# A change to a kernel

A Trainium2 kernel in raw Bass for eight cores. Each change is traced through the code before it is run; then its result is given, and at the end why.

## The inputs

The reference program's inputs, by name, type and shape, before any split over the cores:

~~~text
L0_attn_x: float32 [2, 1024, 128]
L0_attn_W_qkv: float32 [128, 384]
L0_attn_b_qkv: float32 [384]
L0_attn_W_proj: float32 [128, 128]
L0_attn_b_proj: float32 [128]
L0_ffn_gate_w: float32 [128, 16]
L0_ffn_gate_b: float32 [16]
L0_ffn_shared_wg: float32 [128, 64]
L0_ffn_shared_wu: float32 [128, 64]
L0_ffn_shared_wd: float32 [64, 128]
L0_ffn_experts_wg: float32 [16, 128, 64]
L0_ffn_experts_wu: float32 [16, 128, 64]
L0_ffn_experts_wd: float32 [16, 64, 128]
~~~

## The kernel

This version passes the check below. Parts that the changes do not touch are left out, as marked.

~~~python
from contextlib import ExitStack
import numpy as np
from concourse import mybir
F32 = mybir.dt.float32
F32R = mybir.dt.float32r
BF16 = mybir.dt.bfloat16
ALU = mybir.AluOpType
ACT = mybir.ActivationFunctionType
AX_X = mybir.AxisListType.X
CORES = 8
P = 128
B, T, C = 2, 1024, 128
H = 16
DH = C // H
E = 16
I = 64
NCH = E // 2
N = NCH + 1
EPS = 1e-5
SHARING = CORES // B
OWN = T // SHARING
NT = T // P
NI = OWN // P
SLAB = 512
NS = T // SLAB
TPS = SLAB // P
BANK = 512
# ... lines 28 to 39 stand in the diff
def slopes():
    start = 2.0 ** (-(2.0 ** -(np.log2(H) - 3)))
    return np.array([start * start ** i for i in range(H)], np.float32)
# ... lines 43 to 51 left out
def key_columns(core):
    pos = order_of(core)
    at = np.concatenate([pos[:SLAB], pos[:OWN], pos[SLAB:]])
# ... lines 55 to 57 left out
def key_column(p, s, i):
    if p == 1:
        return AGAIN + OWN + s * P
    return (AGAIN if s < NI and i == 0 else 0) + s * P
def positions(core):
    sl = slopes().astype(np.float64)
    pos = order_of(core)
    first = pos[:OWN].min()
# ... lines 66 to 82 stand in the diff
    d = np.abs(np.arange(P)[:, None] - np.arange(P)[None, :])
    table = -0.5 * sl[None, :, None] * d[:, None, :]
    sel = np.zeros((SEL, NCH, 2, I), bf)
# ... lines 86 to 93 left out
EARLY = {"identity": P, "gate_w": E, "gate_b": E}
# ... lines 95 to 97 left out
def lay_out(w):
    early = {"identity": np.eye(P, dtype=np.float32), "gate_w": w["gate_w"], "gate_b": np.tile(w["gate_b"], (P, 1))}
    late = {
        "w_q": w["W_qkv"][:, :C], "w_k": w["W_qkv"][:, C:2 * C], "w_v": w["W_qkv"][:, 2 * C:], "w_proj": w["W_proj"],
        "b_q": np.tile(w["b_qkv"][:C], (P, 1)), "b_k": w["b_qkv"][C:2 * C].reshape(C, 1),
        "b_v": np.tile(w["b_qkv"][2 * C:], (P, 1)), "b_proj": np.tile(w["b_proj"], (P, 1)),
# ... lines 104 to 114 left out
def columns(array, widths):
    views, at = [], 0
# ... lines 117 to 125 left out
DEPTH2 = 4
RING = 4
HID = 3
# ... lines 129 to 137 stand in the diff
    with ExitStack() as ctx:
        def sem(name):
            return ctx.enter_context(nc.semaphore(name))
        def sb(name, cols, dt=F32):
            return ctx.enter_context(nc.sbuf_tensor(name, [P, cols], dt))[:, :]
# ... lines 143 to 146 left out
        ident, gate_w, gate_b = columns(early, EARLY)
# ... lines 148 to 167 left out
        silu = [silu_all[:, k * SLAB:(k + 1) * SLAB] for k in range(HID)]
        hid = [hid_all[:, k * SLAB:(k + 1) * SLAB] for k in range(HID)]
        gated = [sb(f"gated{k}", SLAB) for k in range(2)]
        hid_parts = [[sb(f"hidden_{k}{c}", SLAB, F32R) for c in range(RING)] for k in ("high", "low")]
# ... lines 172 to 191 stand in the diff
        recip = sb("recip", NI * NG * GH).rearrange("p (g i j) -> p g i j", g=NG, i=NI)
        junk = silu_all[:, 0:2 * SLAB].rearrange("p (n t) -> p n t", n=2)
        y_sb = gated[0].rearrange("p (n t) -> p n t", n=2)
        y_first = hid_all[:, 0:NG * NI * GH * DV].rearrange("p (g i j k) -> p g i j k", g=NG, i=NI, j=GH)
# ... lines 196 to 200 left out
        ps = ctx.enter_context(nc.psum_tensor("psum", [P, 8 * BANK], F32))
        bank = [ps[:, b * BANK:(b + 1) * BANK] for b in range(8)]
        gate_ps, up_ps, wt_ps, aux_ps, shared_ps, out_ps = bank[0:2], bank[2:4], bank[4], bank[5], bank[6], bank[7]
        tile_ps, score_ps, acc_ps = bank[0:2], bank[2:4], (bank[4], bank[7])
        yt_ps, mx_ps = aux_ps[:, 0:NI * GH * JW], bank[6][:, 0:OWN]
# ... lines 206 to 208 left out
        early_s, late_s, select_s, ident_bf_s = sem("early"), sem("late"), sem("select"), sem("identity_bf_in")
        raw_s = [sem(f"raw_weights_{k}") for k in range(4)]
        rows_init_s, zeros_s = sem("rows_init"), sem("zeros")
# ... lines 212 to 216 left out
        v_zeros_s, v_more_zeros_s, v_ones_s = sem("v_zeros"), sem("v_more_zeros"), sem("v_ones")
        class Norm:
            def __init__(self, nth, nth_low, tile, tiles, bank_, turned, turned_low, loaded=None):
                self.nth, self.nth_low, self.tile, self.tiles, self.loaded = nth, nth_low, tile, tiles, loaded
                cols = slice(tiles.start * P, tiles.stop * P)
# ... lines 222 to 226 left out
        class Ffn:
            def __init__(self, name, ns, width, norms):
# ... lines 229 to 231 left out
                (self.logits_s, self.z_s, self.tanh_s, self.link_s, self.chosen_s, self.split_s, self.parts_s,
                 self.wt_ps_s, self.wt_s, self.gate_s, self.silu_s, self.up_s, self.gated_s, self.w_s, self.hid_s,
                 self.high_s, self.low_s, self.down_s, self.sum_s, self.turned_s, self.half_s, self.x_s) = (
                    sem(f"{name}_{k}") for k in (
# ... lines 236 to 240 left out
        norm1 = [Norm(s, s, s * TPS, tiles_of(s), (aux_ps, out_ps)[s], xT[0], xT[1], x_in_s[s]) for s in range(NS)]
        norm2 = [Norm(NS + s, None, NT + s * TPS, tiles_of(s), aux_ps, xT2, None) for s in range(NS)]
        norm3 = Norm(2 * NS, NS, 2 * NT, range(NI), aux_ps, xT[0], xT[1])
# ... lines 244 to 257 stand in the diff
        x_bias_s, proj_turned_s, proj_yt_s, proj_s, x_proj_s = (
            sem("x_bias"), sem("proj_turned"), sem("proj_yT"), sem("proj"), sem("x_proj"))
        store_s = sem("store")
        def piece(raw, w, at, size, rows=P):
            return raw, w[0][0:rows, at:at + size], w[1][0:rows, at:at + size]
        PIECES = [piece(raw_gu[:, 0:GU_FIRST], w_gu, 0, GU_FIRST), piece(raw_sd, w_dn, NCH * C, C, I),
                  piece(raw_dn, w_dn, 0, NCH * C), piece(raw_gu[:, GU_FIRST:], w_gu, GU_FIRST, GU - GU_FIRST)]
# ... lines 265 to 272 stand in the diff
            return up_ps[e % 2] if F is ffn1 else bank[e % DEPTH2][:, OWN:2 * OWN]
        def weights_of(F, e):
            return wt_ps if F is ffn1 else (wt_ps, aux_ps)[e % 2][:, 0:OWN]
# ... lines 276 to 289 left out
        def split_hidden(eng, F, n, done):
            rows = rows_of(n % N)
            eng.wait_ge(F.high_s, n + 1)
            eng.tensor_tensor(hid_parts[1][n % RING][rows, 0:F.width], hid[n % HID][rows, 0:F.width],
                              hid_parts[0][n % RING][rows, 0:F.width].bitcast(F32), ALU.subtract).then_inc(done, 1)
        with nc.Block() as block:
            @block.sync
            def _(sp):
                def load_decay(g):
                    at = g % DECAYS * GH
# ... lines 300 to 318 stand in the diff
                sp.dma_start(raw_gu[:, 0:GU_FIRST], d["gate_up"][:, 0:GU_FIRST]).then_inc(raw_s[0], 16)
                sp.dma_start(ident_bf, d["identity_bf"]).then_inc(ident_bf_s, 16)
                sp.dma_start(select[0:SEL], d["select"]).then_inc(select_s, 16)
                sp.dma_start(raw_sd, d["shared_down"]).then_inc(raw_s[1], 16)
                sp.dma_start(raw_dn, d["down"]).then_inc(raw_s[2], 16)
                sp.dma_start(raw_gu[:, GU_FIRST:], d["gate_up"][:, GU_FIRST:]).then_inc(raw_s[3], 16)
# ... lines 325 to 331 stand in the diff
                    load_decay(g)
                for g in range(NG):
                    load_group(0, g)
                for g in range(NG):
                    load_group(1, g)
                    if g < DECAYS:
                        sp.wait_ge(tile_free_s, (g + 1) * SLABS_TILES)
# ... lines 339 to 343 left out
            def _(pool):
# ... lines 345 to 360 left out
                def split_query():
                    q = q_all.rearrange("p (t c) -> p t c", c=COPIES)
                    pool.wait_ge(q_full_s, 1)
                    pool.wait_ge(rows_init_s, 32)
                    pool.tensor_copy(q[:, :, 0:3:2].bitcast(F32R),
                                     q_full.unsqueeze(2).to_broadcast([P, OWN, 2])).then_inc(q_high_s, 1)
                    pool.wait_ge(q_high_s, 1)
# ... lines 368 to 382 stand in the diff
                    pool.tensor_copy(high.bitcast(F32R), tops).then_inc(top_link_s, 1)
                    pool.wait_ge(top_link_s, G + 1)
                    pool.tensor_tensor(low, tops, high, ALU.subtract).then_inc(top_parts_s, 1)
# ... lines 386 to 396 stand in the diff
                    pool.memset(decay_all[:, n * quarter:(n + 1) * quarter], 0.0).then_inc(zeros_s, 1)
                def scale_first(g):
# ... lines 399 to 413 left out
                                   ALU.subtract).then_inc(gate_low_s, 1)
                inverse_deviation(norm1[1])
# ... lines 416 to 422 stand in the diff
                for n in range(NS * N - 1):
                    if n == 12:
                        inverse_deviation(norm2[0])
                        minus_mean(0)
                    split_hidden(pool, ffn1, n, ffn1.low_s)
                    if n == 4:
                        pool.wait_ge(v_zeros_s, 1)
                        pool.wait_ge(v_more_zeros_s, 1)
                        pool.memset(v_heads[:, :, :, DH:DV], 1.0).then_inc(v_ones_s, 1)
                    if n == 5:
                        pool.wait_ge(late_s, 16)
                        pool.tensor_scalar(b_q, b_q, SCALE, None, ALU.mult)
                        pool.tensor_scalar(w_q, w_q, SCALE, None, ALU.mult).then_inc(scaled_q_s, 1)
                    if n == 15:
# ... lines 437 to 462 stand in the diff
                        delta(G + 1 - NG)
                inverse_deviation(norm3)
                for n in range(N - 1):
                    split_hidden(pool, ffn2, n, ffn2.low_s)
            @block.scalar
            def _(act):
# ... lines 469 to 475 left out
                def normalise(s):
                    L = norm2[s]
# ... lines 478 to 489 left out
                def silu_of(F, n):
                    s, c = divmod(n, N)
                    rows = rows_of(c)
# ... lines 493 to 500 left out
                def hidden_high(F, n):
                    rows = rows_of(n % N)
# ... lines 503 to 505 left out
                    act.activation(hid_parts[0][n % RING][rows, 0:F.width], hid[n % HID][rows, 0:F.width],
                                   ACT.Copy).then_inc(F.high_s, 1)
                def sum_out(F, s):
                    act.wait_ge(F.down_s, (s + 1) * N)
                    if s > 0:
                        act.wait_ge(F.turned_s, s)
                    act.activation(out_sb[:, 0:F.width], out_ps[:, 0:F.width], ACT.Copy).then_inc(F.sum_s, 1)
                def keys_high(s):
                    act.wait_ge(k_ps_s, s + 1)
                    if s > 0:
# ... lines 516 to 535 stand in the diff
                        act.wait_ge(y_turned_s, G - 1)
                    act.activation(y_sb[:, G % 2], acc_ps[G % 2][:, 0:OWN], ACT.Copy).then_inc(y_s, 1)
                def factors(g):
                    act.wait_ge(delta_s, g + 1)
                    b = slice(g * SLABS_TILES, (g + 1) * SLABS_TILES)
                    act.activation(factor[:, b], factor[:, b], ACT.Exp).then_inc(factor_s, 1)
# ... lines 542 to 556 left out
                for n in range(NS * N):
# ... lines 558 to 565 left out
                    if n == 14:
                        turned(norm2[0])
# ... lines 568 to 575 stand in the diff
                maxima(0)
                keys_high(1)
# ... lines 578 to 586 stand in the diff
                sums(LAST - 1)
                act.activation(small[:, 1:2], small[:, 0:1], ACT.Silu)
                act.wait_ge(proj_turned_s, 1)
                act.activation(yT, gate_ps[0][:, 0:OWN], ACT.Copy).then_inc(proj_yt_s, 1)
# ... lines 591 to 601 left out
            def _(dve):
                def moments(L):
                    tile_stats(L)
                    mean_var(L)
                def tile_stats(L):
                    if L.loaded is not None:
                        dve.wait_ge(L.loaded, 16)
                    for n in L.tiles:
                        ins = dve.bn_stats(stats[:, 6 * n:6 * (n + 1)], x[:, n])
                    ins.then_inc(stats_s, 1)
                def mean_var(L):
                    dve.wait_ge(stats_s, L.nth + 1)
                    for n in L.tiles:
                        ins = dve.bn_aggr(mv[:, n], stats[:, 6 * n:6 * (n + 1)])
# ... lines 616 to 631 left out
                def route(F, s):
# ... lines 633 to 636 left out
                    for n in range(t.start, t.stop):
                        ins = dve.max(top8[:, n], sig[:, n, 0:E])
# ... lines 639 to 657 left out
                def hidden_of(F, n):
                    s, c = divmod(n, N)
                    rows, e = rows_of(c), n - s - 1
                    to = hid[n % HID][rows, 0:F.width]
# ... lines 662 to 679 left out
                def update(F, s):
                    dve.wait_ge(F.half_s, s + 1)
                    dve.wait_ge(F.turned_s, s + 1)
                    t = F.tiles[s]
                    dve.tensor_tensor(x[:, t], shared_ps[:, 0:F.width].rearrange("p (n c) -> p n c", n=F.tps), x[:, t],
                                      ALU.add).then_inc(F.x_s, 1)
                def keys_low(s):
                    high, low = k_parts
                    dve.wait_ge(k_high_s, s + 1)
                    dve.scalar_tensor_tensor(low, aux_ps, b_k, high, ALU.add,
                                             ALU.subtract).then_inc(k_low_s, 1)
                def query():
                    dve.wait_ge(q_ps_s, 1)
                    dve.wait_ge(scaled_q_s, 1)
# ... lines 694 to 703 stand in the diff
                    dve.tensor_tensor(
                        v_heads[:, s * TPS:(s + 1) * TPS, :, 0:DH],
                        aux_ps.rearrange("p (t h k) -> p t h k", t=TPS, h=H),
                        b_v.rearrange("p (h k) -> p h k", h=H).unsqueeze(1).to_broadcast([P, TPS, H, DH]),
                        ALU.add).then_inc(v_done_s, 1)
                def tile(b):
                    G, r = divmod(b, SLABS_TILES)
                    p, g = divmod(G, NG)
                    j, i = divmod(r, NI)
                    dve.wait_ge(tile_s, b + 1)
                    if p == 1:
                        dve.tensor_reduce(top[:, b:b + 1], tile_ps[b % 2], AX_X, ALU.max).then_inc(tile_free_s, 1)
                        return
                    if r == 0:
                        dve.wait_ge(decay_s[g % DECAYS], 16 * (g // DECAYS + 1))
                    if b >= 2:
                        dve.wait_ge(tile_free_s, b - 1)
# ... lines 721 to 731 stand in the diff
                    turned_ = yt_ps.rearrange("p (i j k) -> p i j k", i=NI, j=GH)[:, :, :, 0:DV]
                    if p == 0:
# ... lines 734 to 736 left out
                    dve.tensor_tensor(y_both[:, g % 2], turned_, y_first[:, g], ALU.add).then_inc(y_read_s, 1)
                    dve.wait_ge(y_read_s, G + 1)
                    dve.reciprocal(recip[:, g], y_both[:, g % 2, :, :, DH]).then_inc(recip_s, 1)
                    dve.wait_ge(recip_s, g + 1)
                    dve.tensor_tensor(
# ... lines 742 to 748 stand in the diff
                for L in norm1:
                    normalise(L)
# ... lines 751 to 761 left out
                for n in range(NS * N):
# ... lines 763 to 768 left out
                    if n == 11:
                        update(ffn1, 0)
                        dve.wait_ge(ffn1.x_s, 1)
                        moments(norm2[0])
                    if n == 15:
# ... lines 774 to 795 stand in the diff
                        dve.tensor_tensor(xs, xs, b_proj.unsqueeze(1).to_broadcast([P, NI, C]),
                                          ALU.add).then_inc(x_bias_s, 1)
                for G in range(LAST - 3, LAST):
# ... lines 799 to 801 left out
                dve.tensor_tensor(x[:, 0:NI], gate_ps[1][:, 0:OWN].rearrange("p (n c) -> p n c", n=NI), x[:, 0:NI],
                                  ALU.add).then_inc(x_proj_s, 1)
# ... lines 804 to 821 left out
            def _(pe):
                def turn(L):
                    for k, n in enumerate(L.tiles):
                        pe.wait_ge(xn_s, L.tile + k + 1)
                        ins = pe.transpose(L.ps[:, k * P:(k + 1) * P], x_n[:, n], ident)
                    ins.then_inc(xn_ps_s, 1)
                def logits(F, s):
                    pe.wait_ge(xt_low_s, F.norms[s].nth_low + 1)
                    to = logits_of(F, s)
                    for k in range(F.tps):
                        cols = slice((s * F.tps + k) * P, (s * F.tps + k + 1) * P)
                        pe.matmul(to[:, k].rearrange("p w e -> p (w e)"), xT[0][:, cols], w_gate, start=True,
                                  stop=False, skip_group_check=True)
                        ins = pe.matmul(to[:, k, 0], xT[1][:, cols], w_gate[:, 0:E], start=False, stop=True,
                                        skip_group_check=True)
                    ins.then_inc(F.logits_s, 1)
                def turn_weights(F, s):
# ... lines 839 to 841 left out
                    for n in range(F.tiles[s].start, F.tiles[s].stop):
                        ins = pe.transpose(aux_ps[0:3 * E].bitcast(BF16)[:, n * P:(n + 1) * P],
                                           wts_parts[:, n].rearrange("p k e -> p (k e)"), ident_bf)
                    ins.then_inc(F.wt_ps_s, 1)
                def product(F, out, at, s):
                    for k, (a, b) in enumerate(PARTS2):
                        ins = pe.matmul(out, w_gu[a][:, at:at + P], xT[b][:, F.cols[s]], start=(k == 0), stop=(k == 2))
# ... lines 849 to 887 left out
                def down(F, n):
# ... lines 889 to 895 left out
                    for k, (a, b) in enumerate(PARTS2):
# ... lines 897 to 900 left out
                        ins = pe.matmul(out_ps[:, 0:F.width], w_dn[a][rows, at:at + C],
# ... lines 902 to 904 left out
                def turn_sum(F, s):
# ... lines 906 to 911 left out
                    for k in range(F.tps):
                        ins = pe.transpose(shared_ps[:, k * P:(k + 1) * P], out_sb[:, k * P:(k + 1) * P], ident)
                    ins.then_inc(F.turned_s, 1)
                def keep_clock(bank_, times):
                    for _ in range(times):
                        pe.matmul(bank_, w_gu[0][:, 0:P], xT[0][:, T - SLAB:], start=True, stop=True)
# ... lines 918 to 937 left out
                def keys(s):
                    pe.matmul(aux_ps, w_k, xT2[:, s * SLAB:(s + 1) * SLAB], start=True, stop=True).then_inc(k_ps_s, 1)
                def query():
                    for i in range(NI):
                        ins = pe.matmul(shared_ps[:, i * P:(i + 1) * P], xT2[:, i * P:(i + 1) * P], w_q,
# ... lines 943 to 956 stand in the diff
                        ins = pe.matmul(aux_ps[:, n * P:(n + 1) * P], xT2[:, at:at + P], w_v, start=True, stop=True)
                    ins.then_inc(v_s, 1)
                def before(n):
                    if n == 11:
                        turn_sum(ffn1, 0)
                    if n == 14:
                        pe.wait_ge(ffn1.wt_s, NS)
                        turn(norm2[0])
# ... lines 965 to 973 stand in the diff
                        keys(0)
                        pe.wait_ge(ffn1.x_s, 1)
                        query()
                def tile(b):
                    G, r = divmod(b, SLABS_TILES)
                    p, g = divmod(G, NG)
# ... lines 980 to 1024 stand in the diff
                    p, g = divmod(G, NG)
                    if w == 0:
                        pe.wait_ge(v_done_s, 1)
                        pe.wait_ge(ffn1.hid_s, NS * N)
                    if G == 1 and s == 0:
                        pe.wait_ge(ffn1.sum_s, NS)
                    if p == 1 and g == 0 and s == 0:
                        pe.wait_ge(v_done_s, 2)
                    if p == 0 and s < NI:
                        pe.wait_ge(decayed_s, g * NI + s + 1)
                    else:
                        pe.wait_ge(exp_s, exps_of(w))
# ... lines 1037 to 1044 stand in the diff
                    pe.wait_ge(y_s, G + 1)
                    if G == 0:
                        pe.wait_ge(v_done_s, NS)
                    else:
                        pe.wait_ge(y_read_s, G)
                    for i in range(NI):
                        ins = pe.transpose(yt_ps[:, i * P:(i + 1) * P], y_sb[:, G % 2, i * P:(i + 1) * P], ident)
                    ins.then_inc(y_turned_s, 1)
# ... lines 1053 to 1064 left out
                pe.wait_ge(ident_bf_s, 16)
                pe.wait_ge(select_s, 16)
                gate_up(ffn1, 2)
# ... lines 1068 to 1109 stand in the diff
                keep_clock(score_ps[1], 4)
                pe.wait_ge(y_out_s, NG)
                for i in range(NI):
                    ins = pe.transpose(gate_ps[0][:, i * P:(i + 1) * P], y[:, i], ident)
                ins.then_inc(proj_turned_s, 1)
                pe.wait_ge(proj_yt_s, 1)
                for i in range(NI):
                    ins = pe.matmul(gate_ps[1][:, i * P:(i + 1) * P], yT[:, i * P:(i + 1) * P], w_proj,
# ... lines 1118 to 1156 left out
~~~

## The check

Each version is built for the chip and then run in the instruction-level simulator with its race detector on. The run must end, and the outputs must be finite and agree with the reference within bounds. A version can fail by a data race, a semaphore race, a deadlock, NaN or inf, wrong values, a read of memory that it has not written, or a refusal by the build. The simulator fills memory that was never written with NaN and refuses most reads of bytes that still belong to an earlier tile. The race detector takes semaphore waits and drains, with what follows from them, as order. Queue order serves between TensorE's matmuls and transposes, except in the row-tile case below; on another engine it does not order a compute instruction's write after an earlier compute instruction's read, whatever the distance. It also counts as data races, when nothing orders them, two engines on one PSUM bank and 32-partition quadrant, reads included; two matmuls from different row tiles of one tiling mode into one bank and quadrant; and two Pool instructions in which different Q7 cores both read or both write the same 16 partitions, the cores being counted from each operand's start partition. A wait on an engine's compute instruction covers its earlier compute instructions. Most reads of SBUF or PSUM bytes last written under another tensor's name are refused, padding included.

## Change 1, to the kernel above

~~~diff
--- before.py
+++ after.py
@@ -28,12 +28,14 @@
 GH = 4
 NG = H // GH
 JW = 32
-VW = JW
+VW = 16
 DV = DH + 1
+VT = H * VW + JW - VW
 COPIES = 4
 STAGED = 2
 FIXED = COPIES - 1
 KEYS = T + OWN
+RAW = T + SLAB
 AGAIN = SLAB
 SEL = 96
 SCALE = float(DH) ** -0.5
@@ -66,17 +68,18 @@
     at, block = key_columns(core)
     mine = pos[block * P] // P
     coef = (at // P < mine) + 0.5 * (at // P == mine)
-    k_fixed = np.zeros((GH, DH, KEYS), np.float32)
+    staged = np.concatenate([np.arange(SLAB + OWN), np.arange(T, RAW)])
+    k_fixed = np.zeros((GH, DH, RAW), np.float32)
     k_fixed[:, 0:2] = -1
-    k_fixed[:, 2:4] = coef * (at - first)
-    k_fixed[:, 4:6] = coef
+    k_fixed[:, 2:4, staged] = coef * (at - first)
+    k_fixed[:, 4:6, staged] = coef
     since = (pos[:OWN] - first).reshape(NI, P).T
     q_all = np.zeros((P, NI, H, DH, COPIES), np.float32)
     for n, part in enumerate(two_parts(sl)):
         q_all[:, :, :, 2 + n, FIXED] = part
     for n, part in enumerate(two_parts(-sl * since[:, :, None])):
         q_all[:, :, :, 4 + n, FIXED] = part
-    return {"q_all": q_all.reshape(P, -1), "k_fixed": k_fixed.reshape(GH * DH, KEYS)}
+    return {"q_all": q_all.reshape(P, -1), "k_fixed": k_fixed.reshape(GH * DH, RAW)}
 def tables():
     bf = mybir.dt.np(BF16)
     sl = slopes().astype(np.float64)
@@ -129,9 +132,8 @@
 SLABS_TILES = GH * NI
 PAIR = 2
 UNITS = GH * TPS // PAIR
-LEAD = 13
-PV_LAG = 2
-SLOTS = 3
+LEAD = 16
+SLOTS = 4
 DECAYS = 2
 LAST = NS * NG
 def build_program(nc, d, x_in, x_out):
@@ -172,20 +174,21 @@
         out_sb = sb("out_sum", SLAB)
         xT2 = sb("xT2", T)
         k_parts = [sb(f"keys_{k}", SLAB) for k in ("high", "low")]
-        raw_rows = sb("raw_rows", STAGED * KEYS).rearrange("p (g t) -> p g t", g=STAGED)
+        raw_rows = sb("raw_rows", STAGED * RAW).rearrange("p (g t) -> p g t", g=STAGED)
         k_rows = sb("k_rows", NG * KEYS, F32R).rearrange("p (g t) -> p g t", g=NG)
         q_full = sb("q_full", OWN)
         q_all = sb("q_all", OWN * COPIES)
         q_blocks = q_all.rearrange("p (i g r) -> p i g r", i=NI, g=NG)
-        q_plain = sb("q_plain", NG * OWN, F32R).rearrange("p (g t) -> p g t", g=NG)
-        q_less_top = [sb(f"q_less_top{k}", OWN, F32R) for k in range(2)]
-        v = sb("v", NT * H * VW)
-        v_heads = v.rearrange("p (t h k) -> p t h k", t=NT, h=H)
+        q_heads = sb("q_heads", NG * GH * OWN, F32R).rearrange("p (g j t) -> p g j t", g=NG, j=GH)
+        q_turned = sb("q_turned", NG * OWN).rearrange("p (g t) -> p g t", g=NG)
+        v = sb("v", NT * VT)
+        v_tiles = v.rearrange("p (t k) -> p t k", t=NT)
+        v_heads = v_tiles[:, :, 0:H * VW].rearrange("p t (h k) -> p t h k", h=H)
         decay_all = sb("decay", DECAYS * GH * (P + SLAB))
         decay = decay_all.rearrange("p (h t) -> p h t", h=DECAYS * GH)
         decay_exp = sb("decay_exp", H * P).rearrange("p (h t) -> p h t", h=H)
-        probs_all = sb("probs", SLOTS * GH * PAIR * OWN)
-        probs = probs_all.rearrange("p (w j s t) -> p w j s t", w=SLOTS, j=GH, s=PAIR)
+        probs_all = sb("probs", SLOTS * GH * OWN)
+        probs = probs_all.rearrange("p (w j t) -> p w j t", w=SLOTS, j=GH)
         top = sb("top", LAST * SLABS_TILES)
         factor = sb("factor", NG * SLABS_TILES)
         y_both = sb("y_both", 2 * NI * GH * DV).rearrange("p (g i j k) -> p g i j k", g=2, i=NI, j=GH)
@@ -244,14 +247,15 @@
         ffn1, ffn2 = Ffn("ffn1", NS, SLAB, norm1), Ffn("ffn2", 1, OWN, [norm3])
         k_ps_s, k_high_s, k_low_s = sem("keys_psum"), sem("keys_high"), sem("keys_low")
         q_ps_s, q_full_s, q_high_s, q_low_s = sem("q_psum"), sem("q_done"), sem("q_high"), sem("q_low")
-        q_turned_s, q_plain_s = sem("q_turned"), [sem(f"q_plain_{k}") for k in range(2)]
+        q_zeros_s, q_turned_s, q_copied_s = sem("q_zeros"), sem("q_turned"), sem("q_copied")
+        first_act_s, first_dve_s, q_heads_s = sem("first_heads_act"), sem("first_heads_dve"), sem("q_heads")
         v_s, v_done_s = sem("v_psum"), sem("v_sbuf")
         shift_link_s, shift_s, scaled_q_s = sem("shift_link"), sem("shift"), sem("q_weights_scaled")
         rows_s = [[sem(f"rows_{s}_{g}") for g in range(NG)] for s in range(NS)]
         rows_done_s = [sem(f"rows_rounded_{s}") for s in range(NS)]
         tile_s, tile_free_s, merged_s = sem("tile"), sem("tile_free"), sem("merged")
         top_link_s, top_parts_s = sem("top_link"), sem("top_parts_done")
-        top_turned_s, top_rows_s = sem("top_turned"), sem("top_rows")
+        top_turned_s, top_copied_s, top_rows_s = sem("top_turned"), sem("top_copied"), sem("top_rows")
         score_s, exp_s, decayed_s, pv_s = sem("scores"), sem("exp"), sem("decayed"), sem("pv")
         y_s, y_turned_s, y_read_s, scaled_s = sem("y"), sem("y_turned"), sem("y_read"), sem("y_scaled")
         delta_s, factor_s, recip_s, y_out_s = sem("delta"), sem("factor_exp"), sem("recip_done"), sem("y_out")
@@ -265,8 +269,7 @@
         def rows_of_head(j):
             return slice(j * JW, (j + 1) * JW)
         def exps_of(w):
-            G, s = divmod(w, TPS)
-            return G * UNITS + (s // PAIR + 1) * GH
+            return PAIR * (w + 1)
         def gate_of(F, e):
             return gate_ps[e % 2] if F is ffn1 else bank[e % DEPTH2][:, 0:OWN]
         def up_of(F, e):
@@ -300,19 +303,18 @@
                     sp.dma_start(decay[:, at:at + GH, 2 * P:3 * P],
                                  d["decay"].rearrange("p (h t) -> p h t", h=H)[:, g * GH:(g + 1) * GH]
                                  ).then_inc(decay_s[g % DECAYS], 16)
-                def load_rows(s, g, copy, part, to, start, size):
-                    rows = raw_rows[copy::COPIES, g % STAGED, to:to + size]
-                    source = k_parts[part][g * JW:(g + 1) * JW, start:start + size]
-                    sp.dma_start(rows, source).then_inc(rows_s[s][g], 16)
+                def load_rows(s, g, copy, part):
+                    times = 2 if s == 0 else 1
+                    rows = raw_rows[copy::COPIES, g % STAGED, s * T:s * T + times * SLAB]
+                    source = k_parts[part][g * JW:(g + 1) * JW].unsqueeze(1).to_broadcast([JW, times, SLAB])
+                    sp.dma_start(rows.rearrange("p (n t) -> p n t", n=times), source).then_inc(rows_s[s][g], 16)
                 def load_group(s, g):
                     if g >= STAGED:
                         sp.wait_ge(rows_done_s[s], g - STAGED + 1)
                     for copy in range(FIXED):
                         part = 0 if copy < 2 else 1
                         sp.wait_ge((k_high_s, k_low_s)[part], s + 1)
-                        load_rows(s, g, copy, part, 0 if s == 0 else AGAIN + OWN, 0, SLAB)
-                        if s == 0:
-                            load_rows(s, g, copy, part, AGAIN, 0, OWN)
+                        load_rows(s, g, copy, part)
                 sp.dma_start(x[:, 0:TPS], x_in[:, 0:TPS]).then_inc(x_in_s[0], 16)
                 sp.dma_start(early, d["early"]).then_inc(early_s, 16)
                 sp.dma_start(x[:, TPS:], x_in[:, TPS:]).then_inc(x_in_s[1], 16)
@@ -325,7 +327,7 @@
                 sp.dma_start(late, d["late"]).then_inc(late_s, 16)
                 sp.dma_start(q_all, d["q_all"]).then_inc(rows_init_s, 16)
                 sp.dma_start(raw_rows[FIXED::COPIES],
-                             d["k_fixed"].unsqueeze(1).to_broadcast([GH * DH, STAGED, KEYS])).then_inc(rows_init_s, 16)
+                             d["k_fixed"].unsqueeze(1).to_broadcast([GH * DH, STAGED, RAW])).then_inc(rows_init_s, 16)
                 sp.dma_start(decay_exp, d["decay_exp"].rearrange("p (h t) -> p h t", h=H)).then_inc(decay_exp_s, 16)
                 sp.wait_ge(zeros_s, 4)
                 for g in range(DECAYS):
@@ -368,15 +370,27 @@
                     pool.tensor_tensor(q[:, :, 1], q_full, q[:, :, 0], ALU.subtract).then_inc(q_low_s, 1)
                 def round_rows(s, g):
                     cols = slice(0, SLAB + OWN) if s == 0 else slice(SLAB + OWN, KEYS)
+                    size = cols.stop - cols.start
                     pool.wait_ge(rows_init_s, 32)
-                    pool.wait_ge(rows_s[s][g], 16 * FIXED * (2 if s == 0 else 1))
-                    pool.tensor_copy(k_rows[:, g, cols], raw_rows[:, g % STAGED, cols]).then_inc(rows_done_s[s], 1)
+                    pool.wait_ge(rows_s[s][g], 16 * FIXED)
+                    pool.tensor_copy(k_rows[:, g, cols],
+                                     raw_rows[:, g % STAGED, s * T:s * T + size]).then_inc(rows_done_s[s], 1)
+                def heads_of(g, done):
+                    for j in range(GH):
+                        rows = rows_of_head(j)
+                        pool.tensor_copy(q_heads[rows, g, j], q_turned[rows, g]).then_inc(done, 1)
+                def plain_heads(g):
+                    pool.wait_ge(q_copied_s, g)
+                    heads_of(g, q_heads_s)
+                def heads_less_top(G):
+                    pool.wait_ge(top_copied_s, G + 1)
+                    heads_of(G % NG, top_rows_s)
                 def split_maxima(G):
                     p, g = divmod(G, NG)
                     if p == 0:
                         pool.wait_ge(tile_free_s, (G + 1) * SLABS_TILES)
                     else:
-                        pool.wait_ge(merged_s, 2 * (G - NG) + 2)
+                        pool.wait_ge(merged_s, G - NG + 1)
                     heads = q_blocks[:, :, g].rearrange("p i (j r) -> p i j r", j=GH)
                     high, low = heads[:, :, :, FIXED], heads[:, :, :, COPIES + FIXED]
                     tops = top[:, G * SLABS_TILES:(G + 1) * SLABS_TILES].rearrange("p (j i) -> p i j", j=GH)
@@ -386,11 +400,11 @@
                 def own_tile(g, s):
                     w = g * TPS + s
                     pool.wait_ge(exp_s, exps_of(w))
-                    block_ = probs[:, w // PAIR % SLOTS, :, s, s * P:(s + 1) * P]
+                    block_ = probs[:, w % SLOTS, :, s * P:(s + 1) * P]
                     pool.tensor_tensor(block_, block_, decay_exp[:, g * GH:(g + 1) * GH], ALU.mult).then_inc(decayed_s, 1)
                 def delta(g):
                     b0, b1 = (slice(n * SLABS_TILES, (n + 1) * SLABS_TILES) for n in (g, NG + g))
-                    pool.wait_ge(merged_s, 2 * g + 2)
+                    pool.wait_ge(merged_s, g + 1)
                     pool.tensor_tensor(factor[:, b0], top[:, b0], top[:, b1], ALU.subtract).then_inc(delta_s, 1)
                 def zeros(n):
                     quarter = DECAYS * GH * (P + SLAB) // 4
@@ -416,7 +430,7 @@
                 weights_low(0)
                 weights_low(1)
                 zeros(3)
-                half = NT * H * VW // 2
+                half = NT * VT // 2
                 pool.memset(v[:, half:], 0.0).then_inc(v_more_zeros_s, 1)
                 split_weights(pool, ffn1, 0)
                 weights_low(2)
@@ -437,26 +451,36 @@
                         split_query()
                     if n == 4:
                         split_weights(pool, ffn1, 1)
+                    if n in (6, 7, 8, 9):
+                        pool.memset(q_heads[:, n - 6], 0.0).then_inc(q_zeros_s, 1)
+                pool.wait_ge(q_zeros_s, NG)
                 round_rows(0, 0)
                 round_rows(0, 1)
+                plain_heads(1)
                 inverse_deviation(norm2[1])
                 minus_mean(1)
+                round_rows(0, 2)
+                plain_heads(2)
                 pool.wait_ge(decay_exp_s, 16)
-                round_rows(0, 2)
                 split_maxima(0)
+                heads_less_top(0)
+                plain_heads(3)
                 for G in range(LAST):
                     p, g = divmod(G, NG)
                     if p == 0:
                         own_tile(g, 0)
+                    if G + 1 < LAST:
+                        split_maxima(G + 1)
+                    if p == 0:
                         own_tile(g, 1)
+                    if G + 1 < LAST:
+                        heads_less_top(G + 1)
                     if G == 0:
                         round_rows(0, 3)
                     elif G < NG:
                         round_rows(1, G - 1)
                     elif G == NG:
                         round_rows(1, NG - 1)
-                    if G + 1 < LAST:
-                        split_maxima(G + 1)
                     if p == 1:
                         scale_first(g)
                     if G + 1 >= NG and G + 1 < LAST:
@@ -516,20 +540,32 @@
                         for g in range(NG):
                             act.wait_ge(rows_s[0][g], 16 * FIXED * 2)
                     act.activation(k_parts[0].bitcast(F32R), aux_ps, ACT.Identity, bias=b_k).then_inc(k_high_s, 1)
-                def plain_query(half):
-                    act.wait_ge(q_turned_s, half + 1)
-                    act.activation(q_plain[:, 2 * half:2 * half + 2], gate_ps[half].rearrange("p (g t) -> p g t", g=2),
-                                   ACT.Copy).then_inc(q_plain_s[half], 1)
+                def first_heads():
+                    act.wait_ge(q_zeros_s, NG)
+                    act.wait_ge(q_turned_s, 1)
+                    for j in range(2):
+                        rows = rows_of_head(j)
+                        act.activation(q_heads[rows, 0, j], score_ps[0][rows, 0:OWN], ACT.Copy).then_inc(first_act_s, 1)
+                def query_out(g):
+                    act.wait_ge(q_turned_s, g // 2 + 1)
+                    act.activation(q_turned[:, g], score_ps[g // 2][:, g % 2 * OWN:(g % 2 + 1) * OWN],
+                                   ACT.Copy).then_inc(q_copied_s, 1)
                 def maxima(G):
                     act.wait_ge(top_turned_s, G + 1)
-                    act.activation(q_less_top[G % 2], mx_ps, ACT.Copy).then_inc(top_rows_s, 1)
+                    if G == 0:
+                        act.wait_ge(q_heads_s, 2 * GH)
+                    elif G < NG:
+                        act.wait_ge(q_heads_s, G * GH)
+                    else:
+                        act.wait_ge(top_rows_s, (G - NG + 1) * GH)
+                    act.activation(q_turned[:, G % NG], mx_ps, ACT.Copy).then_inc(top_copied_s, 1)
                 def exp(u):
-                    w, j = divmod(u, GH)
+                    w, pair = divmod(u, PAIR)
                     if w >= SLOTS:
-                        act.wait_ge(pv_s, PAIR * (w - SLOTS + 1))
+                        act.wait_ge(pv_s, w - SLOTS + 1)
                     act.wait_ge(score_s, u + 1)
-                    act.activation(probs[:, w % SLOTS, j],
-                                   score_ps[u % 2].rearrange("p (s t) -> p s t", s=PAIR), ACT.Exp).then_inc(exp_s, 1)
+                    act.activation(probs[:, w % SLOTS, 2 * pair:2 * pair + 2],
+                                   score_ps[u % 2].rearrange("p (j t) -> p j t", j=2), ACT.Exp).then_inc(exp_s, 1)
                 def sums(G):
                     act.wait_ge(pv_s, (G + 1) * TPS)
                     if G >= 2:
@@ -568,8 +604,11 @@
                     hidden_high(ffn1, n)
                     if n == 14:
                         keys_high(0)
-                plain_query(0)
+                first_heads()
+                query_out(1)
                 sum_out(ffn1, 1)
+                query_out(2)
+                query_out(3)
                 act.activation(small[:, 1:2], small[:, 0:1], ACT.Exp)
                 normalise(1)
                 turned(norm2[1])
@@ -578,9 +617,9 @@
                 for G in range(LAST):
                     for k in range(UNITS):
                         exp(G * UNITS + k)
-                        if k == 3 and G > 0:
+                        if k == 4 and G > 0:
                             sums(G - 1)
-                        if k == 6 and G + 1 < LAST:
+                        if k == 5 and G + 1 < LAST:
                             maxima(G + 1)
                         if k == 1 and G >= NG:
                             factors(G - NG)
@@ -694,10 +733,12 @@
                     dve.tensor_tensor(q_full.rearrange("p (i c) -> p i c", i=NI),
                                       shared_ps[:, 0:OWN].rearrange("p (i c) -> p i c", i=NI),
                                       b_q.unsqueeze(1).to_broadcast([P, NI, C]), ALU.add).then_inc(q_full_s, 1)
-                def plain_query(half):
-                    dve.wait_ge(q_turned_s, half + 1)
-                    dve.tensor_copy(q_plain[:, 2 * half:2 * half + 2], gate_ps[half].rearrange("p (g t) -> p g t", g=2)
-                                    ).then_inc(q_plain_s[half], 1)
+                def first_heads():
+                    dve.wait_ge(q_zeros_s, NG)
+                    dve.wait_ge(first_act_s, 2)
+                    for j in range(2, GH):
+                        rows = rows_of_head(j)
+                        dve.tensor_copy(q_heads[rows, 0, j], score_ps[0][rows, 0:OWN]).then_inc(first_dve_s, 1)
                 def values(s):
                     dve.wait_ge(v_s, s + 1)
                     dve.wait_ge(v_ones_s, 1)
@@ -721,11 +762,11 @@
                     table = decay[:, g % DECAYS * GH + j, i * P:i * P + SLAB]
                     dve.tensor_tensor_reduce(junk[:, b % 2], tile_ps[b % 2], table, 1.0, -3.0e38, ALU.add, ALU.max,
                                              top[:, b:b + 1]).then_inc(tile_free_s, 1)
-                def merge(hh):
-                    half = SLABS_TILES // 2
-                    b0, b1 = slice((hh - 2 * NG) * half, (hh - 2 * NG + 1) * half), slice(hh * half, (hh + 1) * half)
+                def merge(G):
+                    b0, b1 = (slice(n * SLABS_TILES, (n + 1) * SLABS_TILES) for n in (G - NG, G))
                     dve.wait_ge(tile_free_s, b1.stop)
-                    dve.tensor_tensor(top[:, b1], top[:, b1], top[:, b0], ALU.max).then_inc(merged_s, 1)
+                    dve.scalar_tensor_tensor(top[:, b1], top[:, b1], 0.0, top[:, b0],
+                                             ALU.max, ALU.add).then_inc(merged_s, 1)
                 def sums_of(G):
                     p, g = divmod(G, NG)
                     dve.wait_ge(y_turned_s, G + 1)
@@ -742,7 +783,7 @@
                         y[:, :, g * GH * DH:(g + 1) * GH * DH].rearrange("p i (j k) -> p i j k", j=GH),
                         y_both[:, g % 2, :, :, 0:DH], recip[:, g].unsqueeze(3).to_broadcast([P, NI, GH, DH]),
                         ALU.mult).then_inc(y_out_s, 1)
-                dve.memset(v[:, 0:NT * H * VW // 2], 0.0).then_inc(v_zeros_s, 1)
+                dve.memset(v[:, 0:NT * VT // 2], 0.0).then_inc(v_zeros_s, 1)
                 dve.memset(wT, 0.0).then_inc(wt_zero_s, 1)
                 for L in norm1:
                     moments(L)
@@ -774,22 +815,24 @@
                         keys_low(0)
                         query()
                 split_hidden(dve, ffn1, NS * N - 1, last_hidden_low_s)
-                dve.wait_ge(late_s, 16)
-                values(0)
-                plain_query(1)
-                update(ffn1, 1)
-                dve.wait_ge(ffn1.x_s, 2)
-                moments(norm2[1])
+                first_heads()
                 for b in range(LAST * SLABS_TILES):
                     tile(b)
-                    if b == 7:
+                    if b == 1:
+                        dve.wait_ge(late_s, 16)
+                        values(0)
+                    if b == 3:
+                        update(ffn1, 1)
+                        dve.wait_ge(ffn1.x_s, 2)
+                        moments(norm2[1])
+                    if b == 11:
                         keys_low(1)
-                    if b == 14:
+                    if b == 16:
                         values(1)
                     G, r = divmod(b, SLABS_TILES)
-                    if G >= NG and (r + 1) % (SLABS_TILES // 2) == 0:
-                        merge(2 * G + r // (SLABS_TILES // 2))
-                    if r == 4 and G >= 3:
+                    if G >= NG and r == SLABS_TILES - 1:
+                        merge(G)
+                    if r == SLABS_TILES - 1 and G >= 3:
                         sums_of(G - 3)
                     if b == NG * SLABS_TILES + 2:
                         xs = x[:, 0:NI]
@@ -943,14 +986,17 @@
                                         start=True, stop=True)
                     ins.then_inc(q_ps_s, 1)
                 def turn_query(n):
-                    if n == NS * N - 1:
+                    if n == NS * N - 2:
                         pe.wait_ge(q_low_s, 1)
-                        pe.wait_ge(ffn1.silu_s, NS * N)
+                        pe.wait_ge(ffn1.gated_s, NS * NCH)
                         for half in range(2):
                             for k in range(2 * NI):
                                 g, i = 2 * half + k // NI, k % NI
-                                ins = pe.transpose(gate_ps[half][:, k * P:(k + 1) * P], q_blocks[:, i, g], ident)
+                                ins = pe.transpose(score_ps[half][:, k * P:(k + 1) * P], q_blocks[:, i, g], ident)
                             ins.then_inc(q_turned_s, 1)
+                    else:
+                        pe.wait_ge(k_low_s, 1)
+                        values(0)
                 def values(s):
                     for n in range(TPS):
                         at = (s * TPS + n) * P
@@ -965,9 +1011,6 @@
                 def beside(n):
                     if n == 6:
                         turn_weights(ffn1, 1)
-                    if n == 17:
-                        pe.wait_ge(k_low_s, 1)
-                        values(0)
                     if n == 14:
                         pe.wait_ge(scaled_q_s, 1)
                         pe.wait_ge(xt_s, norm2[0].nth + 1)
@@ -980,45 +1023,50 @@
                     j, i = divmod(r, NI)
                     if r == 0:
                         pe.wait_ge(rows_done_s[p], g + 1)
-                    if b < 2:
-                        pe.wait_ge(q_plain_s[0], 1)
-                        pe.wait_ge(q_plain_s[1], 1)
-                    else:
+                    if b == 0:
+                        pe.wait_ge(ffn1.silu_s, NS * N)
+                    if b < 2 * NI:
+                        pe.wait_ge(first_act_s, j + 1)
+                    elif G == 0:
+                        pe.wait_ge(first_dve_s, j - 1)
+                    elif p == 0:
+                        pe.wait_ge(q_heads_s, (g - 1) * GH + j + 1)
+                    if b >= 2:
                         pe.wait_ge(tile_free_s, b - 1)
                     at = key_column(1, 0, i) if p == 1 else OWN if i == 0 else 0
-                    pe.matmul(tile_ps[b % 2], q_plain[rows_of_head(j), g, i * P:(i + 1) * P],
-                              k_rows[rows_of_head(j), g, at:at + SLAB], start=True, stop=True).then_inc(tile_s, 1)
+                    pe.matmul(tile_ps[b % 2], q_heads[:, g, j, i * P:(i + 1) * P],
+                              k_rows[:, g, at:at + SLAB], start=True, stop=True).then_inc(tile_s, 1)
                 def turn_maxima(G):
                     if G == 0:
                         pe.wait_ge(ffn1.x_s, NS)
                     else:
-                        pe.wait_ge(top_rows_s, G)
+                        pe.wait_ge(top_copied_s, G)
                     pe.wait_ge(top_parts_s, G + 1)
                     for i in range(NI):
                         ins = pe.transpose(mx_ps[:, i * P:(i + 1) * P], q_blocks[:, i, G % NG], ident)
                     ins.then_inc(top_turned_s, 1)
                 def scores(u):
-                    w, j = divmod(u, GH)
-                    G, pair = divmod(w, TPS // PAIR)
+                    w, pair = divmod(u, PAIR)
+                    G, s = divmod(w, TPS)
                     p, g = divmod(G, NG)
-                    rows = rows_of_head(j)
-                    if u < 2:
-                        pe.wait_ge(ffn1.gated_s, NS * NCH)
+                    heads = slice(2 * pair, 2 * pair + 2)
+                    if u == 0:
+                        pe.wait_ge(first_dve_s, 2)
+                        pe.wait_ge(q_copied_s, NG - 1)
+                    elif u >= 2:
+                        pe.wait_ge(exp_s, u - 1)
+                    if s == 0:
+                        pe.wait_ge(top_rows_s, G * GH + 2 * pair + 2)
+                    if p == 0 and s < NI:
+                        to = score_ps[u % 2].rearrange("p (j t) -> p j t", j=2)
+                        for i in range(NI):
+                            at, cols = key_column(p, s, i), slice(i * P, (i + 1) * P)
+                            ins = pe.matmul(to[:, :, cols], k_rows[:, g, at:at + P], q_heads[:, g, heads, cols],
+                                            start=True, stop=True)
                     else:
-                        pe.wait_ge(exp_s, u - 1)
-                    if u % UNITS == 0:
-                        pe.wait_ge(top_rows_s, G + 1)
-                    for k in range(PAIR):
-                        s = PAIR * pair + k
-                        to = score_ps[u % 2][:, k * OWN:(k + 1) * OWN]
-                        if p == 0 and s < NI:
-                            for i in range(NI):
-                                at = key_column(p, s, i)
-                                ins = pe.matmul(to[:, i * P:(i + 1) * P], k_rows[rows, g, at:at + P],
-                                                q_less_top[G % 2][rows, i * P:(i + 1) * P], start=True, stop=True)
-                        else:
-                            at = key_column(p, s, 0)
-                            ins = pe.matmul(to, k_rows[rows, g, at:at + P], q_less_top[G % 2][rows], start=True, stop=True)
+                        at = key_column(p, s, 0)
+                        ins = pe.matmul(score_ps[u % 2], k_rows[:, g, at:at + P],
+                                        q_heads[:, g, heads].rearrange("p j t -> p (j t)"), start=True, stop=True)
                     ins.then_inc(score_s, 1)
                 def pv(w):
                     G, s = divmod(w, TPS)
@@ -1037,8 +1085,9 @@
                     if s == 0 and G >= 2:
                         pe.wait_ge(y_s, G - 1)
                     for j in range(GH):
-                        ins = pe.matmul(acc_ps[G % 2][j * JW:(j + 1) * JW, 0:OWN], v_heads[:, p * TPS + s, g * GH + j],
-                                        probs[:, w // PAIR % SLOTS, j, s % PAIR], start=(s == 0), stop=(s == TPS - 1),
+                        at = (g * GH + j) * VW
+                        ins = pe.matmul(acc_ps[G % 2][j * JW:(j + 1) * JW, 0:OWN], v_tiles[:, p * TPS + s, at:at + JW],
+                                        probs[:, w % SLOTS, j], start=(s == 0), stop=(s == TPS - 1),
                                         skip_group_check=True)
                     ins.then_inc(pv_s, 1)
                 def turn_sums(G):
@@ -1068,42 +1117,42 @@
                 pe.wait_ge(ffn1.z_s, NS)
                 turn_weights(ffn1, 0)
                 chunks(ffn1, before, beside, turn_query)
+                pe.wait_ge(ffn1.hid_s, NS * N)
+                tile(0)
+                tile(1)
                 turn_sum(ffn1, 1)
-                pe.wait_ge(ffn1.gated_s, NS * NCH)
-                keep_clock(score_ps[1], 2)
-                for b in range(6):
+                for b in range(2, 9):
                     tile(b)
-                    if b > 0:
-                        keep_clock(acc_ps[1], 1)
+                    keep_clock(acc_ps[0], 1)
                 pe.wait_ge(v_done_s, 1)
                 turn(norm2[1])
-                tile(6)
-                tile(7)
-                keep_clock(acc_ps[1], 1)
+                tile(9)
                 pe.wait_ge(xt_s, norm2[1].nth + 1)
                 keys(1)
-                tile(8)
                 turn_maxima(0)
-                tile(9)
-                done = 10
+                for b in range(10, 13):
+                    tile(b)
+                    keep_clock(acc_ps[0], 1)
+                done = 13
                 for G in range(LAST):
                     for k in range(UNITS):
                         u = G * UNITS + k
                         scores(u)
-                        ahead = min(u + LEAD + 1, 10 + 3 * u // 2, LAST * SLABS_TILES)
+                        ahead = min(u + LEAD + 1, 14 + 3 * u // 2, LAST * SLABS_TILES)
                         for b in range(done, ahead):
                             tile(b)
                         done = max(done, ahead)
                         if u == 3:
                             pe.wait_ge(k_low_s, NS)
                             values(1)
-                        if k % 2 == 1 and u // 2 >= PV_LAG:
-                            pv(u // 2 - PV_LAG)
-                        if k == 6 and G + 1 < LAST:
+                        if k % 4 == 3 and u > 3:
+                            pv(u // 2 - 3)
+                            pv(u // 2 - 2)
+                        if k == 4 and G + 1 < LAST:
                             turn_maxima(G + 1)
-                        if k == 5 and G > 0:
+                        if k == 6 and G > 0:
                             turn_sums(G - 1)
-                for w in range(LAST * TPS - PV_LAG, LAST * TPS):
+                for w in range(LAST * TPS - 2, LAST * TPS):
                     pv(w)
                 turn_sums(LAST - 1)
                 pe.wait_ge(exp_s, LAST * UNITS)
~~~

### Trace

1. The diff in order.
 - Constants: `VW` 32→16, new `VT` = 16*16+32-16 = 272, `RAW` = 1536; `LEAD` 16, `SLOTS` 4, `PV_LAG` gone.
 - `k_fixed` is widened to `RAW`, with `staged` indices.
 - SBUF: `raw_rows` grows, `q_plain`/`q_less_top` give way to `q_heads` and `q_turned`, `v` gets overlapping 32-column windows, `probs` goes per key tile.
 - Semaphores: `q_zeros_s`, `q_copied_s`, `first_act_s`, `first_dve_s`, `q_heads_s`, `top_copied_s`; `exps_of` becomes 2*(w+1).
 - Sync: `load_rows` writes both copies in one DMA.
 - Pool: `round_rows`, `heads_of`, zeroing of `q_heads`, new loop order, `merged_s` counts.
 - ACT: `first_heads`, `query_out`, `maxima`, `exp`, new order.
 - DVE: `first_heads`, `merge`, new placement of `values`, `update`, `sums_of`.
 - PE: query transposes into `score_ps`; `tile` and `scores` over all 128 rows; `pv` on the new `v` windows and `probs` slots; new schedule.

2. Do `k_fixed` and the raw layout agree? `staged` has 768 + 512 = 1280 entries = `KEYS`. For s=0, columns 0:1024 receive two 512-column copies, of which 0:768 are rounded. For s=1, columns 1024:1536 go to `k_rows` 768:1280. `AGAIN`=512 for the second copy matches. This closes.

3. Are the `v` windows inside the row? The last head has at = 15*16 = 240, and 240+32 = 272 = `VT`. Columns 17..31 of a window hold the next head's values. They land in accumulator rows that `[:, :, :, 0:DV]` does not select. `DV`=17 while `VW`=16: is the ones column inside? From `DH = C // H` = 128//16 = 8, `DV` is 9, so the columns a head uses are 0:9 of 16. The window's columns 16:32 are the next head's. Columns 9:16 are also set by `v_heads[:, :, :, DH:DV]` only up to 9, and the rest is zero from the two memsets, 0:1088 and 1088:2176. The 17 mentioned above is corrected to 9. Closes.

4. Is the new `merge` arithmetic wrong? It computes max(top1, 0) + top0. At p=1, `tile` reads `q_heads[:, g, j]`. Tile b=32 is issued at u=16 (`u + LEAD + 1` = 33), and `scores` at u=0 and u=1 waited for `top_rows_s` up to 4. So group 0 already carries its maximum subtracted, and top1 is max(s1)-top0. The merge gives max(max s1, top0), the old value. For the last group, b=56 comes at u=40, after `scores(24)` and `scores(25)`. The changed formula is correct.

5. Are the Pool copies ordered with the memsets? `q_heads` memsets start at partition 0, so cores 2 and 3 write rows 32:64. The copy of head 1 starts at partition 32 and uses cores 0 and 1. `pool.wait_ge(q_zeros_s, NG)` stands between them. For `q_turned`, `maxima(1)` waits for 4 plain copies, `maxima(3)` for 12, and `maxima(4)` for 4 of `top_rows_s`. All cover the prior Pool reads.

6. How do the first query heads leave PSUM? PE at n=16 (`NS * N - 2`, N=9) waits `ffn1.gated_s` ≥ 16 and transposes groups 0 and 1 into `score_ps[0]`, which is bank 2, and groups 2 and 3 into bank 3.
 - ACT `first_heads`: waits `q_turned_s` ≥ 1 and reads bank 2 columns 0:256 on rows 0:64, incrementing `first_act_s` to 2.
 - DVE `first_heads`: waits `q_zeros_s` and `first_act_s` ≥ 2, then reads `score_ps[0][rows, 0:OWN]` on rows 64:96 and 96:128, incrementing `first_dve_s`.
 - ACT next, `query_out(1)`: `act.wait_ge(q_turned_s, g // 2 + 1)` asks for 1, already met. It reads `score_ps[0][:, 256:512]`, bank 2, all four quadrants.

7. Does anything order `query_out(1)` against the DVE reads? DVE's wait orders it after ACT's first two copies only. ACT has no wait on `first_dve_s` before `query_out(1)`; the body is fully printed and the call directly follows `first_heads()`. The users of `first_dve_s` are PE's `tile` and `scores`, both later. So ACT and DVE both read bank 2 in quadrants 2 and 3 with no edge in either direction. The Trainium skill's PSUM page states that such a pair collides, reads against reads included, also at disjoint columns of the bank. The check counts this as a data race. The pair is unordered on every schedule, and ACT issues its read just as DVE is released.

8. Row DMA counts. Old `load_group(0, g)` issued two DMAs for each of 3 copies, 96 in all. The new `load_rows` issues one for each copy with `times`=2, so `rows_s[0][g]` ends at 48. `round_rows` was changed to `16 * FIXED` = 48. ACT's `keys_high(1)` still holds `act.wait_ge(rows_s[0][g], 16 * FIXED * 2)`, which asks for 96. Does any other printed line increment it? Only `load_rows` does, and s=1 uses `rows_s[1]`. The wait can never be met. ACT stops at `keys_high(1)`, which is called after `maxima(0)`. Then `k_high_s` never reaches 2, DVE waits in `keys_low(1)`, and PE stops in `tile(14)`, which waits for `tile_free_s`. This is a certain hang, later on ACT than the pair in step 7.

9. Does the run reach step 7's place before the hang? `query_out(1)` needs `q_turned_s`, which comes from the transposes at n=16. Those need `q_low_s` from Pool, and `first_heads` needs `q_zeros_s` = 4 from the memsets at n=6..9. Neither depends on `keys_high(1)`. DVE reaches its reads after `split_hidden` of chunk 17, whose high part ACT produced just before. Both reads therefore execute.

10. The rest, briefly. `exp` writes slot w%4 and for w≥4 waits `pv_s` ≥ w-3, so w=4 needs pv(0). PE issues pv(0) and pv(1) at u=7 and `scores(8)` at u=8, so that order holds. For w=6, u=12 needs pv(2), issued at u=11. At the end, u=63 issues pv(28) and pv(29), and the tail issues 30 and 31. All 32 are covered.

11. Weighing: two faults stand. The hang in step 8 is certain once ACT reaches `keys_high(1)`. The bank 2 conflict of step 7 is also without order on any schedule, and its accesses execute earlier in the run. The forecast is that the race detector reports the ACT/DVE PSUM bank conflict first. The hang is the alternative if the detector reports only after a completed run.

Verdict before the run: it fails with a data race (chance of passing: 2 in 100).

### Result

The version was refused by the build.

~~~text
AssertionError: memset: ap has dtype dt.float32r, which MEMSET cannot write (the compiler back end fails NEFF generation with NCC_IXCG864, an ISA check); memset a float32 bitcast of the access pattern instead, ap.bitcast(dt.float32), which fills it with the constant's float32 bits (a float32r matmul truncates the low 12 mantissa bits of whatever the tile holds)
  line 1200, in kernel: build(nc, shapes)
  line 1188, in build: build_program(nc, d, d["x"].rearrange(tiled, p=P), out.rearrange(tiled, p=P))
  line 345, in build_program: @block.gpsimd
  line 455, in _: pool.memset(q_heads[:, n - 6], 0.0).then_inc(q_zeros_s, 1)
~~~

## Trying a fix

The build refuses `pool.memset(q_heads[:, n - 6], 0.0)`: `q_heads` is declared `F32R`, and MEMSET cannot write dt.float32r. The change introduced both the tensor and its memset; the message's line 455 is that memset, in the Pool body whose decorator is line 345. The zeros are needed, because `tile` and `scores` now contract all 128 rows. A repair can store zeros through a float32 view; retyping `q_heads` would alter the matmul operands. The other printed memsets write float32 tensors. Two faults that the refusal hid are mended with it: step 7's unordered reads of bank 2 need ACT to wait for DVE's two copies before `query_out(1)`, and step 8's wait in `keys_high` for 96 must ask for the 48 that three row DMAs give.

~~~diff
--- before.py
+++ after.py
@@ -453,5 +453,5 @@
                         split_weights(pool, ffn1, 1)
                     if n in (6, 7, 8, 9):
-                        pool.memset(q_heads[:, n - 6], 0.0).then_inc(q_zeros_s, 1)
+                        pool.memset(q_heads[:, n - 6].bitcast(F32), 0.0).then_inc(q_zeros_s, 1)
                 pool.wait_ge(q_zeros_s, NG)
                 round_rows(0, 0)
@@ -539,5 +539,5 @@
                     if s > 0:
                         for g in range(NG):
-                            act.wait_ge(rows_s[0][g], 16 * FIXED * 2)
+                            act.wait_ge(rows_s[0][g], 16 * FIXED)
                     act.activation(k_parts[0].bitcast(F32R), aux_ps, ACT.Identity, bias=b_k).then_inc(k_high_s, 1)
                 def first_heads():
@@ -606,4 +606,5 @@
                         keys_high(0)
                 first_heads()
+                act.wait_ge(first_dve_s, GH - 2)
                 query_out(1)
                 sum_out(ffn1, 1)
~~~

The view is float32 and stores the same zero bytes, so the refusal goes. The new ACT wait closes no cycle: DVE needs only the Pool memsets and ACT's two earlier copies before it reaches 2. The wait for 48 is met after each group's three DMAs and still covers their reads of `k_parts`. The remaining risk is a further fault in the new schedule, above all the point at which left-out `chunks` calls `turn_query`; the printed counts otherwise close. Chance of passing: 77 in 100.

The patched version failed with a data race.

~~~text
RaceCondition: Serialization hazard (Pool instruction with Q7 core 2 reading SBUF partitions 32-47 then Pool instruction with Q7 core 0 reading SBUF partitions 32-47): the earlier instruction is Pool instruction #64 and engine Pool is only synchronized with Pool instructions through #61 when the current instruction issues; two Q7 cores both reading, or both writing, the same 16 SBUF partitions at the same time can corrupt data and hang the Pool engine (seen on trn2 hardware). Make the Pool engine wait for the earlier instruction's completion before it issues the current one.
Earlier instruction:
I-234 :  PL TensorCopy wait:S[rows_0_1]>=48 out=[dt.float32r@k_rows_set+1280:[[5120, 128], [1, 768]]] in=[dt.float32@raw_rows_set+1536:[[3072, 128], [1, 768]]]  update:S[rows_rounded_0]++1
Current instruction:
[cut]
~~~

### A second try, on top of the first

The first try cured the build's refusal; the run now shows a fault it hid. Pool's `round_rows(0, 1)`, the printed copy I-234, starts at partition 0, so core 2 reads partitions 32-47. The current instruction is cut; by order it is likely head 1's copy in `plain_heads(1)`, which starts at 32, where core 0 reads them. Step 5 ordered only the memsets against these copies. The change's `heads_of` creates this clash on both sides: each call needs the preceding full-height instruction finished, and the following one needs the four copies finished. The cure waits for `rows_done_s` before the plain copies, for `decayed_s` before `heads_less_top`, since `own_tile(g, 1)` follows the maxima there, and for each call's last copy after it. `top_copied_s` already covers `split_maxima`.

~~~diff
--- before.py
+++ after.py
@@ -382,8 +382,13 @@
                 def plain_heads(g):
                     pool.wait_ge(q_copied_s, g)
+                    pool.wait_ge(rows_done_s[0], min(g + 1, NG - 1))
                     heads_of(g, q_heads_s)
+                    pool.wait_ge(q_heads_s, g * GH)
                 def heads_less_top(G):
                     pool.wait_ge(top_copied_s, G + 1)
+                    if G > 0:
+                        pool.wait_ge(decayed_s, min(G, NG) * NI)
                     heads_of(G % NG, top_rows_s)
+                    pool.wait_ge(top_rows_s, (G + 1) * GH)
                 def split_maxima(G):
                     p, g = divmod(G, NG)
~~~

Every added wait names work that Pool issued before it, so none can deadlock: `rows_done_s[0]` is 2, then 3, at the plain calls, `decayed_s` is 2 after each own pair up to 8, and each call adds `GH`. Copies of different heads touch different rows, and a repeated head has the same core on the same rows. What remains is a hazard elsewhere in the later schedule that this stop hid, or one resting on left-out Pool lines. Chance of passing: 77 in 100.

The patched version passed the check.

The run confirms that the patched version builds and runs without a reported race, though not on a chip. No run tested the bank 2 wait or the 48 alone. The patch cures the faults, giving up overlap between Pool instructions and between `query_out(1)` and DVE's copies. "The other printed memsets write float32 tensors" guesses at `wT`, whose declaration is left out. "DVE needs only" omits `high_s`, awaited by its last `split_hidden`.

## Why change 1 failed

Slicing keeps a tensor's dtype, and the build accepts no float32r operand for a memset; that rule comes from the message. Before the change no `q_heads` existed: `q_plain` and `q_less_top` were float32r too, but the printed lines filled them with copies, not memsets. The view `.bitcast(F32)` gives the same bytes the bits of 0.0, and the buffer stays float32r for the matmuls.

The second fault has another rule. The check counts Q7 cores from an operand's start partition, and two Pool instructions in which different cores both read or both write the same 16 partitions need a wait between them, even with different tensors. The Trainium skill's GPSIMD page says that consecutive Pool instructions are no barrier between the cores. The wait `pool.wait_ge(q_zeros_s, NG)` covers the memsets and Pool's work before them, not the `round_rows` calls that follow it. The report's current instruction is cut, so naming it as head 1's copy in `plain_heads(1)` is inferred from the printed order and from the core numbers.

On a chip. The build refuses this version, so no program exists and nothing reaches a chip.

The trace in hindsight. Step 5 stopped short. It took up the `q_heads` memsets only for their order against the copies, and did not check the operand's dtype. Step 1 listed the zeroing but not `F32R`. The declaration and the memset are both printed. Of the other printed memsets, those of `v` write a plain float32 tensor; the declarations behind `decay_all` in `sb("decay", ...)` are float32 as well, and that of `wT` is left out.

Step 5 also named the differing cores, but applied them to the memsets alone. The same count from the start partition sets heads 1 to 3 of `heads_of` against full-height neighbours such as `round_rows` and `own_tile`, before or after a call, wherever no wait stands between.

Step 7's pair and step 8's unreachable 96 match the code, but no run showed either: the first stopped in the build, and the next version already had both mended. Step 9's conclusion that both reads execute, and step 11's forecast of the bank conflict, took for granted that the version builds, so the verdict named the wrong kind of failure. Step 3 first gave `DV` as 17 and then corrected it to 9. Its sentence that the window's columns 16:32 are the next head's is false for the last head, where they are the zeroed padding 256:272.

To carry over. When a change adds a memset, read the dtype from the tensor's declaration: a float32r access pattern is refused by the build, and a float32 bitcast of it is accepted. When it puts Pool instructions whose operands start at different partitions near each other, count the cores from each start, for reads and for writes, and look for a wait wherever different cores meet on the same 16 partitions.
